# Four-layer image network: selective scan, line propagation, gated and deformable convolution

A Trainium2 kernel in raw Bass, and a series of changes to it. Each change is traced through the code, then its result is given.

The kernel keeps eight images of 128 channels in SBUF as `G.X` and works on them in place, layer by layer, with group normalisation scales computed from `G.stats`. `layer0` is a selective scan over chunks of 512 pixels, `layer1` carries lines across the image in four directions, `layer2` is a gated convolution, and `layer3` is a deformable convolution that gathers corner values from a table in DRAM by indirect DMA. Each `nc.Block()` gives every engine its own program, and semaphores order the engines within it. Many semaphores in `layer0` and `layer3` receive a credit of 32 from SP, so that waits for a count of the previous round can be written without a special case for the first round. `apart` puts a semaphore increment between a wait and the instruction that follows it.

## The inputs

The reference program's inputs, by name, type and shape:

~~~text
x: float32 [8, 128, 64, 64]
L0_conv_conv_w: float32 [64, 64, 3, 3]
L0_conv_conv_b: float32 [64]
L0_conv_expand_w: float32 [64, 128]
L0_conv_concat_w: float32 [128, 64]
L0_conv_concat_b: float32 [64]
L0_conv_ln_g: float32 [64]
L0_conv_ln_b: float32 [64]
L0_conv_in_w: float32 [64, 256]
L0_conv_in_b: float32 [256]
L0_conv_conv1d_w: float32 [3, 128]
L0_conv_conv1d_b: float32 [128]
L0_conv_xproj_w: float32 [128, 36]
L0_conv_dt_w: float32 [4, 128]
L0_conv_dt_b: float32 [128]
L0_conv_A_log: float32 [128, 16]
L0_conv_D_ssm: float32 [128]
L0_conv_out_w: float32 [128, 64]
L0_conv_out_b: float32 [64]
L1_conv_w_down: float32 [128, 128, 9]
L1_conv_w_up: float32 [128, 128, 9]
L1_conv_w_right: float32 [128, 128, 9]
L1_conv_w_left: float32 [128, 128, 9]
L2_conv_w1: float32 [128, 128, 5, 1]
L2_conv_w3: float32 [128, 1, 3, 1]
L2_conv_w4: float32 [128, 3, 1, 8]
L3_conv_offset_w: float32 [27, 128, 3, 3]
L3_conv_offset_b: float32 [27]
L3_conv_dcn_w: float32 [128, 128, 3, 3]
L3_conv_dcn_b: float32 [128]
L3_conv_gamma: float32 [128]
L3_conv_beta: float32 [128]
~~~

## The kernel

This version passes the check below. Parts that the changes do not touch are left out, as marked.

~~~python
from contextlib import ExitStack
import concourse.bass as bass
import numpy as np
from concourse import mybir
F32 = mybir.dt.float32
F32R = mybir.dt.float32r
U32 = mybir.dt.uint32
ALU = mybir.AluOpType
ACT = mybir.ActivationFunctionType
AX_X = mybir.AxisListType.X
P = 128
B, H, W = 8, 64, 64
HW = H * W
CH = 512
NCH = HW // CH
ROWS = CH // W
HALF = 64
NS = 16
PADH, PADW = 3, 2
HP, WP = H + 2 * PADH, W + 2 * PADW
TAPS = 9
CREDIT = 32
def after(eng, sem, k, lag=0):
    eng.wait_ge(sem, k + (1 + CREDIT - lag))
def apart(eng, passed):
    eng.sem_inc(passed, 1)
def host_constants():
    ident = np.eye(P, dtype=np.float32)
    group_mean = np.kron(np.eye(P // 4), np.full((4, 4), 0.25)).astype(np.float32)
    mean64 = np.zeros((P, P), np.float32)
    mean64[:HALF, :] = 1.0 / HALF
    centre = np.zeros((P, P), np.float32)
    centre[:HALF, :HALF] = np.eye(HALF) - 1.0 / HALF
    pick = np.zeros((P, 32), np.float32)
    for k in range(64):
        pick[k, k % 32] = 1.0
    small = np.concatenate([ident, group_mean, mean64, centre, pick], axis=1)
    p = np.arange(P)
    base = np.zeros((P, 2, NCH, TAPS, 4), np.float32)
    for t in range(HW // P):
        for k in range(TAPS):
            base[:, 0, t // 4, k, t % 4] = 2 * t + p // W + k // 3
            base[:, 1, t // 4, k, t % 4] = p % W + k % 3
    return small, base.reshape(P, -1)
def group_norm_scales(nc, ctx_outer, G):
    with ExitStack() as ctx:
        def sem(name):
            return ctx.enter_context(nc.semaphore(f"{name}_{G.tag}"))
        tag = G.tag
        mv = ctx.enter_context(nc.sbuf_tensor(f"gn_mv{tag}", [P, B, 2], F32))
        moments = ctx.enter_context(nc.sbuf_tensor(f"gn_moments{tag}", [P, 2, B], F32))
        mean = ctx.enter_context(nc.sbuf_tensor(f"gn_mean{tag}", [P, 2, B], F32))
        var = ctx.enter_context(nc.sbuf_tensor(f"gn_var{tag}", [P, B], F32))
        ps = ctx.enter_context(nc.psum_tensor(f"gn_ps{tag}", [P, 2, B], F32))
# ... lines 55 to 77 left out
            def _(pe):
                pe.wait_ge(s_step, B + 3)
                nc.tensor.matmul(ps[:].rearrange("p a b -> p (a b)"), G.group_mean, moments[:].rearrange("p a b -> p (a b)"),
                                 start=True, stop=True).then_inc(s_ps, 1)
            @block.scalar
            def _(act):
                act.wait_ge(s_step, B + 6)
                nc.scalar.activation(mv[:, :, 0], mean[:, 1, :], ACT.Sqrt, bias=G.eps5[:, 0:1]).then_inc(s_std, 1)
def load_image_and_statistics(nc, G, x_dram):
    with ExitStack() as ctx:
        s_x = [ctx.enter_context(nc.semaphore(f"x_landed{b}")) for b in range(B)]
        s_c = ctx.enter_context(nc.semaphore("constants_landed"))
        s_st = ctx.enter_context(nc.semaphore("load_stats_done"))
        with nc.Block() as block:
            @block.sync
            def _(sp):
                sp.dma_start(G.small[:], G.d["small"]).then_inc(s_c, 16)
                for b in range(B):
                    sp.dma_start(G.X[:, b, :], x_dram[b]).then_inc(s_x[b], 16)
                sp.wait_ge(s_c, 16)
            @block.vector
            def _(dve):
                nc.vector.memset(G.eps5[:], 1e-5).then_inc(s_st, 1)
                for b in range(B):
                    dve.wait_ge(s_x[b], 16)
                    for c in range(NCH):
                        nc.vector.bn_stats(G.stats[:, b, c, :], G.X[:, b, c * CH:(c + 1) * CH]).then_inc(s_st, 1)
                dve.wait_ge(s_st, 1 + B * NCH)
def layer1(nc, G):
    NI, PAD = 2, TAPS // 2
    with ExitStack() as ctx:
        def sb(name, shape, dt=F32):
            return ctx.enter_context(nc.sbuf_tensor(name, shape, dt))
        def sem(name):
            return ctx.enter_context(nc.semaphore(name))
        S = sb("prop_S", [P, 4, H, W])
        wt = sb("prop_w", [P, 2, TAPS * P])
        cur = sb("prop_cur", [P, 2, 2, NI, W + 2 * PAD])
        ps = [ctx.enter_context(nc.psum_tensor(f"prop_ps{s}", [P, NI, W], F32)) for s in range(2)]
        s_zero, s_norm, s_w = sem("p_borders_zero"), sem("p_S_normed"), [sem("p_w0"), sem("p_w1")]
        s_conv = [sem("p_conv0"), sem("p_conv1")]
        s_line = [sem("p_line0"), sem("p_line1")]
        s_kept = [sem("p_kept0"), sem("p_kept1")]
        s_stat = sem("p_stats")
        XV = G.X[:].rearrange("p b (h w) -> p b h w", h=H)
        names = ["w_down", "w_up", "w_right", "w_left"]
        def line(buf, d, b0, s, idx):
            lo = b0 + NI * s
            if d < 2:
                return buf[:, lo:lo + NI, idx, :]
            return buf[:, lo:lo + NI, :, idx]
        def place(d, t):
            return t if d % 2 == 0 else t * -1 + (H - 1)
        with nc.Block() as block:
            @block.sync
            def _(sp):
                for a in range(2):
                    for d in range(4):
                        D = 4 * a + d
                        if D >= 2:
                            for s in range(2):
                                sp.wait_ge(s_conv[s], (H - 1) * (D - 1))
                        sp.dma_start(wt[:, D % 2, :], G.d[names[d]]).then_inc(s_w[D % 2], 16)
            @block.scalar
            def _(act):
                for a in range(2):
                    if a:
                        for s in range(2):
                            act.wait_ge(s_line[s], H * 4 * a)
                    for k in range(4):
                        b = 4 * a + k
                        act.activation(S[:, k, :, :], XV[:, b, :, :], ACT.Identity, bias=G.shift[:, b:b + 1],
                                       scale=G.rstd[:, b:b + 1]).then_inc(s_norm, 1)
                    act.wait_ge(s_norm, 4 * (a + 1))
                    for d in range(3):
# ... lines 153 to 162 left out
            def _(pool):
                pool.memset(cur[:].rearrange("p a b c d -> p (a b c d)"), 0.0).then_inc(s_zero, 1)
                for a in range(2):
                    d = 3
                    m0 = H * (4 * a + d)
                    def add(t, turn):
                        for s in range(2):
                            pool.wait_ge(s_line[s], m0 + t + 1)
                            xl = line(XV, d, 4 * a, s, place(d, t))
                            pool.tensor_tensor(xl, xl, cur[:, s, turn, :, PAD:PAD + W], ALU.add).then_inc(s_kept[s], 1)
                    for s in range(2):
                        pool.wait_ge(s_kept[s], m0)
                    pool.wait_ge(s_norm, 4 * (a + 1))
                    with pool.Fori(0, H // 2) as j:
                        add(2 * j, 0)
                        add(2 * j + 1, 1)
            @block.tensor
            def _(pe):
                for a in range(2):
                    for d in range(4):
                        D = 4 * a + d
                        m0 = H * D
                        pe.wait_ge(s_w[D % 2], 16 * (D // 2 + 1))
                        def conv(t, turn):
                            for s in range(2):
                                pe.wait_ge(s_line[s], m0 + t)
                                for k in range(TAPS):
                                    mm = pe.matmul(ps[s][:], wt[:, D % 2, k * P:(k + 1) * P],
                                                   cur[:, s, 1 - turn, :, k:k + W], start=(k == 0), stop=(k == TAPS - 1))
                                mm.then_inc(s_conv[s], 1)
                        with pe.Fori(0, H // 2 - 1) as j:
                            conv(2 * j + 1, 1)
                            conv(2 * j + 2, 0)
                        conv(H - 1, 1)
            @block.vector
            def _(dve):
                dve.wait_ge(s_zero, 1)
                for a in range(2):
                    dve.wait_ge(s_norm, 4 * (a + 1))
                    for d in range(4):
                        D = 4 * a + d
# ... lines 204 to 214 left out
                        if D == 0:
                            for s in range(2):
                                dve.wait_ge(s_conv[s], 1)
                                dve.scalar_tensor_tensor(cur[:, s, 1, :, PAD:PAD + W], ps[s][:], 0.0,
                                                         line(S, d, 0, s, place(d, 1)), ALU.max, ALU.add).then_inc(s_line[s], 1)
                        else:
                            step(1, 1)
                        with dve.Fori(0, H // 2 - 1) as j:
# ... lines 223 to 226 left out
                    for b in range(4 * a, 4 * a + 4):
                        for c in range(NCH):
                            dve.bn_stats(G.stats[:, b, c, :], G.X[:, b, c * CH:(c + 1) * CH]).then_inc(s_stat, 1)
                dve.wait_ge(s_stat, B * NCH)
def layer2(nc, G, x3_dram):
    K1, K3, GT = 5, 3, 3
    K7 = K1 + K3 - 1
    with ExitStack() as ctx:
        def sb(name, shape, dt=F32):
            return ctx.enter_context(nc.sbuf_tensor(name, shape, dt))
        def sem(name):
            return ctx.enter_context(nc.semaphore(name))
# ... lines 239 to 248 left out
        ps3 = ctx.enter_context(nc.psum_tensor("l2_ps3", [P, 2, CH], F32))
        ps4 = ctx.enter_context(nc.psum_tensor("l2_ps4", [P, 2, CH], F32))
# ... lines 251 to 253 left out
        XV = G.X[:].rearrange("p b (h w) -> p b h w", h=H)
        with nc.Block() as block:
            @block.sync
            def _(sp):
                sp.dma_start(w1[:], G.d["l2_w1"]).then_inc(s_ld, 16)
                sp.dma_start(w3[:].rearrange("p a o -> p (a o)"), G.d["l2_w3"].to_broadcast([P, K3 * P])).then_inc(s_ld, 16)
                sp.dma_start(w4g[:], G.d["l2_w4"]).then_inc(s_ld, 16)
                with sp.Fori(0, B) as b:
                    sp.wait_ge(s_x, b * NCH + NCH)
                    sp.dma_start(x3_dram[b], G.X[:, b, :]).then_inc(s_out, 16)
                sp.wait_ge(s_out, 16 * B)
            @block.gpsimd
            def _(pool):
# ... lines 267 to 275 left out
                for j in range(K7):
                    first = True
                    for a in range(K3):
                        if 0 <= j - a < K1:
                            dst = w7[:, j, :] if first else tmp[:]
                            done(pool.tensor_tensor(dst, w1[:, j - a, :], w3[:, a, :], ALU.mult))
                            if not first:
# ... lines 283 to 287 left out
                for k in range(GT):
                    done(pool.tensor_copy(w4[:, k, :].rearrange("p (r g) -> p r g", g=8),
                                          w4g[:, k:k + 1, :].to_broadcast([P, P // 8, 8])))
                pool.sem_inc(s_w, 100)
                with pool.Fori(0, B) as b:
                    for c in range(NCH):
# ... lines 294 to 346 left out
            def _(dve):
                for b in range(B):
                    for c in range(NCH):
                        g = b * NCH + c
                        dve.wait_ge(s_t3, g + 1)
                        dve.wait_ge(s_gate, g + 1)
                        if g >= 2:
                            dve.wait_ge(s_x, g - 1)
                        dve.tensor_tensor(prod[:, c % 2, :], ps3[:, c % 2, :], gate[:, c % 2, :], ALU.mult).then_inc(s_prod, 1)
                        if g >= 1:
                            bb, cc = (g - 1) // NCH, (g - 1) % NCH
                            dve.wait_ge(s_x, g)
                            dve.bn_stats(G.stats[:, bb, cc, :], G.X[:, bb, cc * CH:(cc + 1) * CH]).then_inc(s_st, 1)
                dve.wait_ge(s_x, B * NCH)
                dve.bn_stats(G.stats[:, B - 1, NCH - 1, :], G.X[:, B - 1, (NCH - 1) * CH:]).then_inc(s_st, 1)
                dve.wait_ge(s_st, B * NCH)
def layer0_weights(nc, G, T):
    with ExitStack() as ctx:
        def sb(name, shape, dt=F32):
            return ctx.enter_context(nc.sbuf_tensor(name, shape, dt))
# ... lines 367 to 374 left out
        ps = ctx.enter_context(nc.psum_tensor("w_ps", [P, 8, P], F32))
        s_zero, s_ld, s_mm, s_v = [ctx.enter_context(nc.semaphore(f"w0_{n}")) for n in ("zero", "landed", "products", "made")]
        concat_b, ln_g, ln_b, out_b, d_ssm = (cols[:, k:k + 1] for k in range(5))
        c1w = cols[:, 5:8]
        with nc.Block() as block:
            @block.gpsimd
            def _(pool):
                for t in (T.conv, folded, in_raw, cols, T.bc, T.out, T.fin_b, T.dt_b):
                    flat = t[:] if len(t.shape) == 2 else t[:].rearrange("p a b -> p (a b)")
                    pool.memset(flat, 0.0).then_inc(s_zero, 1)
                pool.memset(T.one[:], 1.0).then_inc(s_zero, 1)
            @block.sync
            def _(sp):
                sp.wait_ge(s_zero, 9)
                loads = [(expand[:], "expand_wT"), (concat[:], "concat_w"), (in_raw[0:HALF, :], "in_w"),
                         (concat_b[0:HALF, :], "concat_b"), (ln_g[0:HALF, :], "ln_g"), (ln_b[0:HALF, :], "ln_b"),
                         (out_b[0:HALF, :], "out_b"), (d_ssm, "D_ssm"), (c1w, "conv1d_w"), (T.conv1d_b[:], "conv1d_b"),
                         (xproj[:], "xproj_w"), (xdt[:], "xproj_dtT"), (dtw[:], "dt_w"), (T.dt_b[:], "dt_b"),
                         (T.A[:], "A_log"), (T.out[:, 0:HALF], "out_w"), (T.in_b[:], "in_b"),
                         (T.conv[HALF:P, :, HALF:P], "conv_w"), (T.fin_b[HALF:P, :], "conv_b"),
                         (T.fin_b[0:HALF, :], "concat_b")]
                for dst, name in loads:
                    sp.dma_start(dst, G.d[name]).then_inc(s_ld, 16)
                sp.wait_ge(s_ld, 16 * len(loads))
                sp.sem_inc(s_ld, 1000)
            @block.tensor
            def _(pe):
                pe.wait_ge(s_ld, 1000)
                pe.matmul(ps[0:HALF, 0, 0:HALF], concat[:], expand[:], start=True, stop=True).then_inc(s_mm, 1)
                pe.matmul(ps[0:HALF, 4, 0:HALF], expand[:], concat[:], start=True, stop=True).then_inc(s_mm, 1)
                pe.wait_ge(s_v, 2)
                pe.matmul(ps[:, 0, :], folded[:], G.centre, start=True, stop=True).then_inc(s_mm, 1)
                pe.matmul(ps[:, 4, 0:1], G.centre, concat_b, start=True, stop=True).then_inc(s_mm, 1)
                pe.wait_ge(s_v, 4)
                pe.matmul(ps[:, 0, :], xdt[:], dtw[:], start=True, stop=True).then_inc(s_mm, 1)
                for h in range(2):
                    pe.matmul(ps[:, 4, h:h + 1], in_raw[:, h * P:(h + 1) * P], ln_b, start=True, stop=True).then_inc(s_mm, 1)
            @block.scalar
            def _(act):
                act.wait_ge(s_ld, 1000)
                act.activation(T.A[:], T.A[:], ACT.Exp).then_inc(s_zero, 1)
            @block.vector
            def _(dve):
# ... lines 418 to 434 left out
                dve.tensor_tensor(T.fin_b[0:HALF, :], T.fin_b[0:HALF, :], out_b[0:HALF, :], ALU.add).then_inc(s_v, 1)
                dve.wait_ge(s_zero, 10)
                dve.tensor_scalar(T.A[:], T.A[:], -1.0, None, ALU.mult).then_inc(s_v, 1)
                dve.wait_ge(s_v, 16)
def layer0(nc, G):
    with ExitStack() as ctx:
        def sb(name, shape, dt=F32):
            return ctx.enter_context(nc.sbuf_tensor(name, shape, dt))
# ... lines 443 to 469 left out
        state = sb("m_state", [P, NS])
        pf = [ctx.enter_context(nc.psum_tensor(f"m_pf{i}", [P, CH], F32)) for i in range(2)]
        pB = ctx.enter_context(nc.psum_tensor("m_pB", [P, 2, CH], F32))
        pC = ctx.enter_context(nc.psum_tensor("m_pC", [P, 2, CH], F32))
        pY = ctx.enter_context(nc.psum_tensor("m_pY", [P, CH], F32))
        pO = ctx.enter_context(nc.psum_tensor("m_pO", [P, CH], F32))
        XV = G.X[:].rearrange("p b (h w) -> p b h w", h=H)
        class s:
            pass
        credited = []
        def sem(name):
            q = ctx.enter_context(nc.semaphore("m_" + name))
            credited.append(q)
            return q
        s.p1, s.tc, s.sq, s.var, s.lnv, s.rstd, s.u = (sem(n) for n in ("p1", "tc", "sq", "var", "lnv", "rstd", "u"))
        s.halo, s.xs, s.z, s.xse, s.sz, s.cv, s.xc = (sem(n) for n in ("halo", "xs", "z", "xse", "sz", "cv", "xc"))
        s.dtp, s.bc, s.xb, s.abs, s.e, s.ln, s.bhi, s.blo = (sem(n) for n in ("dtp", "bc", "xb", "abs", "e", "ln", "bhi", "blo"))
        s.r1, s.r2, s.r3, s.dt, s.dtx = (sem(n) for n in ("rest1", "rest2", "rest3", "dt", "dtx"))
        s.dterm, s.y, s.out, s.fin, s.add, s.st = (sem(n) for n in ("dterm", "y", "out", "fin", "add", "stats"))
        s.B, s.C, s.dA, s.U, s.S, s.HC, s.state = (sem(n) for n in ("B", "C", "dA", "U", "S", "HC", "state"))
        s.pair, s.sum = sem("pair"), sem("sum")
        s.zero, s.xn, s.border = sem("zero"), sem("xn"), sem("border")
        s.passed = ctx.enter_context(nc.semaphore("m_waits_passed"))
        PE_AT = {0: ["centre"], 1: ["variance"], 5: ["scan input"], 6: ["gate input"], 7: ["convolve"], 9: ["project"]}
        ACT_AT = {0: ["centre"], 2: ["deviation"], 5: ["scan input"], 7: ["silu"], 9: ["dt argument"], 10: ["round B, C"],
                  11: ["log"]}
        POOL_AT = {3: ["normalise"], 4: ["halo"], 13: ["softplus"], 15: ["dt * x"]}
        DVE_AT = {11: ["rest of B, C"], 12: ["softplus"], 15: ["dt"]}
        CONV_AT = {8: 1, 10: 1, 11: 2, 12: 1, 13: 2, 14: 1, 15: 1}
        SUM_AT = {5: 0, 6: 1, 8: 2, 10: 3, 12: 4, 14: 5}
        LATE_SUM_AT = {0: 6, 2: 7}
        def front_pe(b, g, par, what, rows):
            pe = nc.tensor
            if what == "centre":
                after(pe, s.xn, b)
                after(pe, s.blo, g, 1)
                pe.matmul(pf[0][:].rearrange("p (h w) -> p h w", w=W), T.centred[:], rows,
                          start=True, stop=True).then_inc(s.p1, 1)
            if what == "variance":
                after(pe, s.sq, g)
                after(pe, s.xb, g, 1)
                pe.matmul(pf[1][:], G.mean64, sq[:], start=True, stop=True).then_inc(s.var, 1)
            if what == "scan input":
                after(pe, s.u, g)
                pe.matmul(pf[0][:], T.inw[:, 0:P], tc[:], start=True, stop=True).then_inc(s.xs, 1)
# ... lines 515 to 588 left out
        def front_dve(g, par, what):
# ... lines 590 to 598 left out
            if what == "dt":
# ... lines 600 to 602 left out
                dve.scalar_tensor_tensor(dt[:, par, :], tc[:], 0.0, rest[:], ALU.max, ALU.add).then_inc(s.dt, 1)
        def image(eng, at, start, chunk, front, finish):
            with eng.Fori(0, B) as b:
                start(b)
                for n in range(NS):
                    for what in at.get(n, ()):
                        front(b, b * NCH, 0, 0, what)
                def one(c, par, prev, has_next):
                    def next_front(n):
                        for what in at.get(n, ()) if has_next else ():
                            front(b, b * NCH + c + 1, c + 1, 1 - par, what)
                    chunk(b, b * NCH + c, c, par, prev, next_front)
                one(0, 0, False, True)
                with eng.Fori(0, NCH // 2 - 1) as j:
                    one(2 * j + 1, 1, True, True)
                    one(2 * j + 2, 0, True, True)
                one(NCH - 1, 1, True, False)
                finish(b, b * NCH + NCH - 1, NCH - 1, 1)
        with nc.Block() as block:
            @block.sync
            def _(sp):
                for q in credited:
                    sp.sem_inc(q, CREDIT)
            @block.tensor
            def _(pe):
                def rows(c, dy, dx):
                    return xn[:, bass.ds(c * ROWS + (PADH + dy), ROWS), PADW + dx:PADW + dx + W]
                def front(b, g, c, par, what):
                    front_pe(b, g, par, what, rows(c, 0, 0))
# ... lines 632 to 678 left out
            def _(act):
                def start(b):
                    after(act, s.border, 0)
                    after(act, s.out, b * NCH, 1)
                    act.activation(xn[:, PADH:PADH + H, PADW:PADW + W], XV[:, b, :, :], ACT.Identity,
                                   bias=G.shift[:, bass.ds(b, 1)], scale=G.rstd[:, bass.ds(b, 1)]).then_inc(s.xn, 1)
                def result(b, g, c, par):
                    after(act, s.out, g)
                    after(act, s.add, g, 1)
                    act.activation(fin[:], pO[:], ACT.Relu, bias=T.fin_b[:, 0:1]).then_inc(s.fin, 1)
                def chunk(b, g, c, par, prev, next_front):
                    for n in range(NS):
                        m = NS * g + n
                        if n == 0:
                            after(act, s.dt, g)
                        after(act, s.S, m, 4)
                        act.activation(dA[:, n % 4, :], dt[:, par, :], ACT.Exp, scale=T.A[:, n:n + 1]).then_inc(s.dA, 1)
                        if prev and n == 5:
                            result(b, g - 1, c, par)
                        next_front(n)
                image(act, ACT_AT, start, chunk, lambda b, g, c, par, what: front_act(g, par, what), result)
            @block.gpsimd
            def _(pool):
                pool.memset(xn[:].rearrange("p a b -> p (a b)"), 0.0).then_inc(s.border, 1)
                def start(b):
                    after(pool, s.S, b * NCH * NS, 1)
                    after(pool, s.state, b * NCH * NS, 1)
                    apart(pool, s.passed)
                    pool.memset(state[:], 0.0).then_inc(s.zero, 1)
                    after(pool, s.cv, b * NCH, 1)
                    after(pool, s.xse, b * NCH, 1)
                    after(pool, s.halo, b * NCH, 1)
                    apart(pool, s.passed)
                    pool.memset(xs[:, CH:CH + 2], 0.0).then_inc(s.zero, 1)
                def add_pair(g, k):
                    after(pool, s.HC, NS * g + 2 * k + 1)
                    after(pool, s.sum, 8 * g + k, 2)
                    pool.tensor_tensor(hs[:, k % 2, :], hc[:, (2 * k) % 4, :], hc[:, (2 * k + 1) % 4, :],
                                       ALU.add).then_inc(s.pair, 1)
                def result(b, g, c, par):
                    after(pool, s.fin, g)
                    xg = XV[:, b, bass.ds(c * ROWS, ROWS), :]
                    pool.tensor_tensor(xg, xg, fin[:].rearrange("p (h w) -> p h w", w=W), ALU.add).then_inc(s.add, 1)
                def chunk(b, g, c, par, prev, next_front):
                    for n in range(NS):
                        m = NS * g + n
                        if n % 2 == 0 and n:
                            add_pair(g, n // 2 - 1)
                        after(pool, s.S, m)
                        last = hb[:, n % 4, CH - 1:CH]
                        pool.tensor_tensor(state[:, n:n + 1], last, T.one[:], ALU.mult).then_inc(s.state, 1)
                        if prev and n == 6:
                            result(b, g - 1, c - 1, par)
                        next_front(n)
                    add_pair(g, NS // 2 - 1)
                image(pool, POOL_AT, start, chunk, lambda b, g, c, par, what: front_pool(b, g, par, what), result)
# ... lines 735 to 776 left out
                def finish(b, g, c, par):
                    gated(g, par)
                    statistics(b, c, g)
                image(dve, DVE_AT, lambda b: after(dve, s.zero, 2 * b + 1), chunk, lambda b, g, c, par, what: front_dve(g, par, what), finish)
                after(dve, s.st, B * NCH - 1)
def layer3(nc, G, x3_dram, out):
    E = W + 1
    NT = CH // P
    NG = TAPS * NT
    RING = 9
    NM = 13
    NO = 3 * TAPS
    FIRST = 20
    NCLEAR = -(-E // RING)
    TAB_DMA = 8 * 16
    with ExitStack() as ctx:
        def sb(name, shape, dt=F32):
            return ctx.enter_context(nc.sbuf_tensor(name, shape, dt))
        def sem(name):
            return ctx.enter_context(nc.semaphore(name))
        def bank(name, shape):
            return ctx.enter_context(nc.psum_tensor(name, shape, F32))
        table = nc.dram_tensor("corner_table", (2, E, E, 4 * P), F32).ap()
# ... lines 800 to 803 left out
        vecs = sb("d_vecs", [P, 3])
        s_const, s_zero, s_border = sem("d_constants"), sem("d_zeros"), sem("d_border_zeroed")
        with ExitStack() as ctx2:
            def sb2(name, shape, dt=F32):
                return ctx2.enter_context(nc.sbuf_tensor(name, shape, dt))
# ... lines 809 to 814 left out
            I = sb2("d_I", [P, 2, NG], mybir.dt.int32)
            WT = sb2("d_WT", [P, 2, 2, NG])
            J = sb2("d_J", [P, NG])
            tb = sb2("d_table_base", [P, 1])
            IDX = sb2("d_idx", [P, 2 * NCH, NG], U32)
            W4 = sb2("d_w4", [P, 2 * NCH, NG * 4])
            idx_now = sb2("d_idx_now", [P, NG], U32)
            w_now = sb2("d_w_now", [P, NG * 4])
            ring = sb2("d_ring", [P, RING, 4 * P])
            R = sb2("d_mix", [P, 3, NT, P])
            samp = sb2("d_samp", [P, 3, CH])
            ps_off = ctx2.enter_context(nc.psum_tensor("d_ps_off", [NO, CH], F32))
            ps_tab = ctx2.enter_context(nc.psum_tensor("d_ps_tab", [P, NT, P], F32))
            ps_om = ctx2.enter_context(nc.psum_tensor("d_ps_om", [P, NT, NO], F32))
            ps_s = [ctx2.enter_context(nc.psum_tensor(f"d_ps_s{i}", [P, NT, P], F32)) for i in range(3)]
            ps_out = ctx2.enter_context(nc.psum_tensor("d_ps_out", [P, CH], F32))
            s_offs = sem("d_offsets_out")
            s_omT = sem("d_offsets_turned")
            s_tabT = sem("d_table_turned")
            s_tT = sem("d_table_tile_out")
            s_tab = sem("d_table_stored")
            s_math = sem("d_index_steps")
            s_mix = sem("d_mix_steps")
            s_turn = sem("d_samples_turned")
            s_samp = sem("d_samples_out")
            s_dcn = sem("d_taps_summed")
            s_out = sem("d_output_kept")
            s_xn, s_xc, s_conv, s_mask = sem("d_xn_ready"), sem("d_xc_ready"), sem("d_offsets_summed"), sem("d_mask")
            s_wnow, s_inow, s_r0, s_st = sem("d_w_now"), sem("d_idx_now"), sem("d_corner0"), sem("d_stats")
            s_passed, s_passed_dve = sem("d_waits_passed"), sem("d_waits_passed_dve")
            s_clear = sem("d_second_table_cleared")
            s_land = [sem(f"d_landed{i}") for i in range(RING)]
            s_tb = sem("d_table_base_set")
            XV = G.X[:].rearrange("p b (h w) -> p b h w", h=H)
            def passes(eng, body, head=None):
                if head:
                    head(0, None)
                with eng.Fori(0, NCH) as c:
                    body(0, None, c)
                with eng.Fori(1, B) as p:
                    if head:
                        head(p, p - 1)
                    with eng.Fori(0, NCH) as c:
                        body(p, p - 1, c)
                if head:
                    head(None, B - 1)
                with eng.Fori(0, NCH) as c:
                    body(None, B - 1, c)
            def mixed(m):
                return 3 * (m - m % 2) + 4 + m % 2 + 1
            with nc.Block() as block:
                @block.sync
                def _(sp):
                    for dst, n in ((base[:].rearrange("p a c k -> p (a c k)"), "base"), (off_w[:], "off_w"),
                                   (off_b[:], "off_b"), (dcn_w[:], "dcn_w"), (vecs[:, 0:1], "dcn_b"),
                                   (vecs[:, 1:2], "gamma"), (vecs[:, 2:3], "beta")):
                        sp.dma_start(dst, G.d[n]).then_inc(s_const, 16)
                    for s in (s_offs, s_omT, s_tabT, s_tT, s_tab, s_math, s_mix, s_turn, s_samp, s_dcn, s_out):
                        sp.sem_inc(s, CREDIT)
                    sp.wait_ge(s_const, 16 * 7)
                @block.gpsimd
                def _(pool):
                    pool.memset(xn[:].rearrange("p h w -> p (h w)"), 0.0).then_inc(s_zero, 1)
                    pool.memset(tb[:], 0.0).then_inc(s_zero, 1)
                    pool.memset(ring[:].rearrange("p r e -> p (r e)"), 0.0).then_inc(s_zero, 1)
                    pool.wait_ge(s_zero, 3)
            with nc.Block() as block:
                @block.sync
                def _(sp):
# ... lines 884 to 891 left out
                    def store(pT, pG, c):
                        if pT is None:
                            return
                        gT = NCH * pT + c
                        sp.wait_ge(s_tT, gT + (1 + CREDIT))
# ... lines 897 to 900 left out
                                    dst = table[pT % 2, bass.ds(ROWS * c + (yy + 1 - dy), NT, 2), 1 - dx:1 - dx + W,
                                                slot * P:(slot + 1) * P].rearrange("q x c -> x q c")
                                    sp.dma_start(dst, tT[yy * W:(yy + 1) * W, :, :]).then_inc(s_tab, 16)
                    def second_table(pT, pG):
                        if pT is not None and pG is not None:
                            sp.wait_ge(s_clear, 16 * NCLEAR)
                    passes(sp, store, second_table)
                    sp.wait_ge(s_tab, TAB_DMA * NCH * B + CREDIT)
                @block.gpsimd
                def _(pool):
                    flat = table.rearrange("a y x e -> (a y x) e")
                    for x0 in range(0, E, RING):
                        n = min(RING, E - x0)
                        pool.dma_start(table[1, :, x0:x0 + n, :], ring[0:E, 0:n, :]).then_inc(s_clear, 16)
                    def gather(pT, pG, c):
                        if pG is None:
                            return
                        gG = NCH * pG + c
                        pool.wait_ge(s_math, NM * gG + (NM + CREDIT))
                        for m in range(NG):
                            if m in (0, FIRST):
                                lo, hi = (0, FIRST) if m == 0 else (FIRST, NG)
                                apart(pool, s_passed)
                                pool.tensor_copy(idx_now[:, lo:hi], IDX[:, gG % (2 * NCH), lo:hi]).then_inc(s_inow, 1)
                                pool.wait_ge(s_inow, 2 * gG + (1 if m == 0 else 2))
                            pool.wait_ge(s_mix, 3 * NG * gG + (mixed(m + NG - RING) - 3 * NG + CREDIT))
                            apart(pool, s_passed)
                            pool.indirect_dma_start(
                                out=ring[:, m % RING, :], out_offset=None, in_=flat,
                                in_offset=bass.IndirectOffsetOnAxis(ap=idx_now[:, m:m + 1], axis=0),
                            ).then_inc(s_land[m % RING], 16)
                    def whole_table(pT, pG):
                        if pG is not None:
                            pool.wait_ge(s_clear, 16 * NCLEAR)
                            pool.wait_ge(s_tab, TAB_DMA * NCH * pG + (TAB_DMA * NCH + CREDIT))
                            apart(pool, s_passed)
                    passes(pool, gather, whole_table)
                @block.scalar
                def _(act):
                    def norm(pT, pG):
                        if pT is None:
                            return
                        act.activation(xn[:, PADH:PADH + H, PADW:PADW + W], XV[:, pT, :, :], ACT.Identity,
                                       bias=G.shift[:, bass.ds(pT, 1)], scale=G.rstd[:, bass.ds(pT, 1)]).then_inc(s_xn, 1)
                    def chunk(pT, pG, c):
                        doT, doG = pT is not None, pG is not None
                        if doT:
                            gT = NCH * pT + c
                        if doG:
                            gG = NCH * pG + c
                        def keep_samples(k):
                            act.wait_ge(s_turn, NG * gG + (NT * (k + 1) + CREDIT))
                            act.wait_ge(s_dcn, TAPS * gG + (k - 3 + 1 + CREDIT))
                            act.activation(samp[:, k % 3, :], ps_s[k % 3][:].rearrange("p t c -> p (t c)"),
                                           ACT.Copy).then_inc(s_samp, 1)
                        for k in range(TAPS):
                            if doG:
                                if k == 0:
# ... lines 959 to 1026 left out
                                if k == 1:
                                    pe.wait_ge(s_xc, gT + 1)
                                    pe.wait_ge(s_tT, gT + CREDIT)
                                    for t in range(NT):
                                        pe.matmul(ps_tab[:, t, :], xc[:, t * P:(t + 1) * P], G.ident, start=True,
                                                  stop=True).then_inc(s_tabT, 1)
                                if k == 6:
                                    pe.wait_ge(s_offs, gT + (1 + CREDIT))
                                    pe.wait_ge(s_math, NM * gT + CREDIT)
                                    for t in range(NT):
                                        pe.matmul(ps_om[:, t, :], om_s[:, t * P:(t + 1) * P], G.ident[0:NO, 0:NO],
                                                  start=True, stop=True).then_inc(s_omT, 1)
                        if doG:
                            contract(TAPS - 1)
                    passes(pe, chunk)
                @block.vector
                def _(dve):
                    def next_table(pT, pG):
                        if pT is not None and pG is not None:
                            dve.wait_ge(s_math, NM * NCH * pT + CREDIT)
                            dve.tensor_scalar(tb[:], tb[:], -1.0, float(E * E), ALU.mult, ALU.add).then_inc(s_tb, 1)
                            dve.wait_ge(s_tb, pT)
                            apart(dve, s_passed_dve)
                    def indices(pT, gT, c):
                        step = 0
                        def do(make):
                            nonlocal step
                            dve.wait_ge(s_math, NM * gT + (step + CREDIT))
                            make().then_inc(s_math, 1)
                            step += 1
                        slot = gT % (2 * NCH)
                        dve.wait_ge(s_mask, gT + 1)
                        do(lambda: dve.tensor_tensor(V[:].rearrange("p a (k t) -> p a k t", t=NT),
                                                     ps_om[:, :, 0:2 * TAPS].rearrange("p t (k a) -> p a k t", a=2),
                                                     base[:, :, c, :].rearrange("p a (k t) -> p a k t", t=NT), ALU.add))
                        do(lambda: dve.tensor_scalar(V[:], V[:], 0.0, float(H + 1), ALU.max, ALU.min))
                        do(lambda: dve.tensor_copy(I[:], V[:]))
                        do(lambda: dve.tensor_copy(F[:], I[:]))
                        do(lambda: dve.tensor_tensor(T1[:], F[:], V[:], ALU.is_gt))
                        do(lambda: dve.tensor_tensor(F[:], F[:], T1[:], ALU.subtract))
                        do(lambda: dve.tensor_scalar(F[:], F[:], float(H), None, ALU.min))
                        do(lambda: dve.tensor_tensor(WT[:, :, 1, :], V[:], F[:], ALU.subtract))
                        do(lambda: dve.tensor_scalar(WT[:, :, 0, :], WT[:, :, 1, :], -1.0, 1.0, ALU.mult, ALU.add))
                        do(lambda: dve.scalar_tensor_tensor(J[:], F[:, 0, :], float(E), F[:, 1, :], ALU.mult, ALU.add))
                        do(lambda: dve.tensor_scalar(IDX[:, slot, :], J[:], tb[:, 0:1], None, ALU.add))
# ... lines 1072 to 1078 left out
                    def chunk(pT, pG, c):
# ... lines 1080 to 1088 left out
                        for k in range(TAPS):
                            if doG:
                                for t in range(0, NT, 2):
                                    first = 3 * (NT * k + t)
                                    for corner in range(1, 4):
                                        for j in range(2):
                                            m = NT * k + t + j
                                            if corner == 1:
                                                dve.wait_ge(s_r0, NG * gG + (m + 1))
                                            else:
                                                dve.wait_ge(s_mix, 3 * NG * gG + (first + 2 * (corner - 2) + j + 1 + CREDIT))
                                            dve.scalar_tensor_tensor(
# ... lines 1101 to 1110 left out
        HB = HW // 2
# ... lines 1112 to 1140 left out
            def _(act):
                act.wait_ge(s_step, 1)
                act.activation(std[:], mv[:, 1:2], ACT.Sqrt, bias=G.eps5[:, 0:1]).then_inc(s_std, 1)
                act.wait_ge(s_step, 5)
                for n in range(2 * B):
                    b, h = n // 2, n % 2
                    if n >= 2:
                        act.wait_ge(s_y, n - 1)
                    act.activation(z[:, n % 2, :], G.X[:, b, h * HB:(h + 1) * HB], ACT.Identity,
                                   bias=shift[:, 0:1], scale=scale[:, 0:1]).then_inc(s_z, 1)
            @block.gpsimd
            def _(pool):
                for n in range(2 * B):
                    b, h = n // 2, n % 2
                    if n >= 4:
                        pool.wait_ge(s_sum, n - 3)
                    pool.dma_start(x3[:, n % 4, :], x3_dram[b][:, h * HB:(h + 1) * HB]).then_inc(s_x3[n % 4], 16)
            @block.sync
            def _(sp):
                for n in range(2 * B):
                    b, h = n // 2, n % 2
                    sp.wait_ge(s_sum, n + 1)
                    sp.dma_start(out[b][:, h * HB:(h + 1) * HB], G.X[:, b, h * HB:(h + 1) * HB]).then_inc(s_stored, 16)
                sp.wait_ge(s_stored, 16 * 2 * B)
def build_program(nc, d, out):
# ... lines 1166 to 1168 left out
    x3 = nc.dram_tensor("x3_scratch", (B, P, HW), F32).ap()
    with ExitStack() as ctx:
        def sb(name, shape, dt=F32):
            return ctx.enter_context(nc.sbuf_tensor(name, shape, dt))
# ... lines 1173 to 1189 left out
def lay_out(i):
    def c(a):
        return np.ascontiguousarray(a)
    small, base = host_constants()
    o = {"x": c(i["x"].reshape(B, P, HW)), "small": small, "base": base}
# ... lines 1195 to 1221 left out
    for n in ("dcn_b", "gamma", "beta"):
        o[n] = c(i[f"L3_conv_{n}"].reshape(P, 1))
    return o
def kernel(**inputs):
    import concourse.bacc as _bacc
# ... lines 1227 to 1229 left out
    d = {k: nc.dram_tensor(f"in_{k}", a.shape, mybir.dt.from_np(a.dtype), kind="ExternalInput").ap()
         for k, a in arrays.items()}
    out = nc.dram_tensor("out_dram", (B, P, HW), F32, kind="ExternalOutput").ap()
    build_program(nc, d, out)
    r = _run(nc, [{f"in_{k}": a for k, a in arrays.items()}], core_ids=[0])
    return r.results[0]["out_dram"].reshape(B, P, H, W)
~~~

## The check

Each version is built for the chip and then run in the instruction-level simulator with its race detector on. The run must end, and the outputs must be finite and agree with the reference within bounds. A version can fail by a data race (a PSUM bank conflict among them), a semaphore race, a deadlock, NaN or inf, wrong values, a read of memory that it has not written, or a refusal by the build. The simulator fills memory that was never written with NaN and refuses most reads of bytes that still belong to an earlier tile.

## Change 1, to the kernel above

~~~diff
--- before.py
+++ after.py
@@ -118,7 +118,7 @@
         s_conv = [sem("p_conv0"), sem("p_conv1")]
         s_line = [sem("p_line0"), sem("p_line1")]
         s_kept = [sem("p_kept0"), sem("p_kept1")]
-        s_stat = sem("p_stats")
+        s_stat, s_half = sem("p_stats"), sem("p_half")
         XV = G.X[:].rearrange("p b (h w) -> p b h w", h=H)
         names = ["w_down", "w_up", "w_right", "w_left"]
         def line(buf, d, b0, s, idx):
@@ -127,7 +127,7 @@
                 return buf[:, lo:lo + NI, idx, :]
             return buf[:, lo:lo + NI, :, idx]
         def place(d, t):
-            return t if d % 2 == 0 else t * -1 + (H - 1)
+            return t if d % 2 == 0 else (H - 1) - t
         with nc.Block() as block:
             @block.sync
             def _(sp):
@@ -924,7 +924,7 @@
                                 pool.tensor_copy(idx_now[:, lo:hi], IDX[:, gG % (2 * NCH), lo:hi]).then_inc(s_inow, 1)
                                 pool.wait_ge(s_inow, 2 * gG + (1 if m == 0 else 2))
                             pool.wait_ge(s_mix, 3 * NG * gG + (mixed(m + NG - RING) - 3 * NG + CREDIT))
-                            apart(pool, s_passed)
+                            apart(pool, s_zero)
                             pool.indirect_dma_start(
                                 out=ring[:, m % RING, :], out_offset=None, in_=flat,
                                 in_offset=bass.IndirectOffsetOnAxis(ap=idx_now[:, m:m + 1], axis=0),
~~~

The change creates an unused semaphore `s_half` in `layer1`, writes the reversed index in `place` as `(H - 1) - t`, and has `apart` increment `s_zero` instead of `s_passed` before each indirect DMA in `gather`. Two things are to be checked: whether `place` yields the same line for a `Fori` expression `t` as before, and whether no wait on `s_zero` depends on a count these increments alter.

GpSimdE calls `add(2 * j, 0)` and `add(2 * j + 1, 1)` with `d = 3` and `j` from 0 to 31, so `t` runs from 0 to 63. The kernel already combines loop values with integers on either side and with a minus: `2 * j`, `p - 1`, `t * -1 + (H - 1)`. Both forms of the index have factor -1 on `t` and constant 63. `line` therefore takes columns 63 down to 0 of `XV`, as required.

The three memsets of `layer3` bring `s_zero` to 3, and `pool.wait_ge(s_zero, 3)` ends GpSimdE's part of the first block. `gather` stands in the second block, behind that wait in the same engine's program. It adds 36 per chunk over 64 chunks, which takes the count from 3 to 2307, all from GpSimdE. The wait is past before the first of these, and a `wait_ge` for 3 stays met as the count rises. The `sem_inc` still stands between the wait on `s_mix` and the DMA. `s_half` only occupies one semaphore.

Verdict: it passes the check.

Result: the version passed the check.

## Change 2, to the kernel above

~~~diff
--- before.py
+++ after.py
@@ -920,7 +920,7 @@
                         for m in range(NG):
                             if m in (0, FIRST):
                                 lo, hi = (0, FIRST) if m == 0 else (FIRST, NG)
-                                apart(pool, s_passed)
+                                apart(pool, s_zero)
                                 pool.tensor_copy(idx_now[:, lo:hi], IDX[:, gG % (2 * NCH), lo:hi]).then_inc(s_inow, 1)
                                 pool.wait_ge(s_inow, 2 * gG + (1 if m == 0 else 2))
                             pool.wait_ge(s_mix, 3 * NG * gG + (mixed(m + NG - RING) - 3 * NG + CREDIT))
@@ -933,7 +933,7 @@
                         if pG is not None:
                             pool.wait_ge(s_clear, 16 * NCLEAR)
                             pool.wait_ge(s_tab, TAB_DMA * NCH * pG + (TAB_DMA * NCH + CREDIT))
-                            apart(pool, s_passed)
+                            apart(pool, s_zero)
                     passes(pool, gather, whole_table)
                 @block.scalar
                 def _(act):
@@ -1046,7 +1046,7 @@
                             dve.wait_ge(s_math, NM * NCH * pT + CREDIT)
                             dve.tensor_scalar(tb[:], tb[:], -1.0, float(E * E), ALU.mult, ALU.add).then_inc(s_tb, 1)
                             dve.wait_ge(s_tb, pT)
-                            apart(dve, s_passed_dve)
+                            apart(dve, s_zero)
                     def indices(pT, gT, c):
                         step = 0
                         def do(make):
~~~

The change makes three `apart` calls in `layer3` increment `s_zero`: before the `idx_now` copy and in `whole_table` on GpSimdE, and in `next_table` on VectorE. Two things are to be checked: whether `s_zero` can take increments from GpSimdE and VectorE without their order mattering to any wait, and whether the wait for the three memsets on `s_zero` is over before any of these increments can run.

GpSimdE adds to `s_zero` twice per chunk before the `idx_now` copy, 128 times over 64 chunks, and once in `whole_table` for each `pG` from 0 to 7. VectorE adds in `next_table` where both `pT` and `pG` exist, which `eng.Fori(1, B)` makes seven times. With the three memsets the sum is 146 in every interleaving. The wait is `pool.wait_ge(s_zero, 3)`, and a count of 3 or more keeps it met. Once it is past, the order between the two engines decides nothing.

That wait closes GpSimdE's part of the first `nc.Block()`, and all the new increments stand in the second. For GpSimdE program order puts them behind it. For VectorE the block's end does so: the kernel uses it as a join of the engines, as in `layer1`, where ScalarE's first activations read `G.X` without a wait although GpSimdE wrote it in an earlier block. All three memsets are counted before either engine adds.

Verdict: it passes the check.

Result: the version passed the check.

## Change 3, on top of change 2

This one passes the check and is taken as given; a later change starts from it.

~~~diff
--- before.py
+++ after.py
@@ -920,7 +920,7 @@
                         for m in range(NG):
                             if m in (0, FIRST):
                                 lo, hi = (0, FIRST) if m == 0 else (FIRST, NG)
-                                apart(pool, s_zero)
+                                apart(pool, s_passed)
                                 pool.tensor_copy(idx_now[:, lo:hi], IDX[:, gG % (2 * NCH), lo:hi]).then_inc(s_inow, 1)
                                 pool.wait_ge(s_inow, 2 * gG + (1 if m == 0 else 2))
                             pool.wait_ge(s_mix, 3 * NG * gG + (mixed(m + NG - RING) - 3 * NG + CREDIT))
~~~

## Change 4, on top of change 1

~~~diff
--- before.py
+++ after.py
@@ -22,8 +22,8 @@
 CREDIT = 32
 def after(eng, sem, k, lag=0):
     eng.wait_ge(sem, k + (1 + CREDIT - lag))
-def apart(eng, passed):
-    eng.sem_inc(passed, 1)
+def apart(eng, sem):
+    eng.wait_ge(sem, 1)
 def host_constants():
     ident = np.eye(P, dtype=np.float32)
     group_mean = np.kron(np.eye(P // 4), np.full((4, 4), 0.25)).astype(np.float32)
@@ -489,7 +489,6 @@
         s.B, s.C, s.dA, s.U, s.S, s.HC, s.state = (sem(n) for n in ("B", "C", "dA", "U", "S", "HC", "state"))
         s.pair, s.sum = sem("pair"), sem("sum")
         s.zero, s.xn, s.border = sem("zero"), sem("xn"), sem("border")
-        s.passed = ctx.enter_context(nc.semaphore("m_waits_passed"))
         PE_AT = {0: ["centre"], 1: ["variance"], 5: ["scan input"], 6: ["gate input"], 7: ["convolve"], 9: ["project"]}
         ACT_AT = {0: ["centre"], 2: ["deviation"], 5: ["scan input"], 7: ["silu"], 9: ["dt argument"], 10: ["round B, C"],
                   11: ["log"]}
@@ -703,12 +702,12 @@
                 def start(b):
                     after(pool, s.S, b * NCH * NS, 1)
                     after(pool, s.state, b * NCH * NS, 1)
-                    apart(pool, s.passed)
+                    apart(pool, s.border)
                     pool.memset(state[:], 0.0).then_inc(s.zero, 1)
                     after(pool, s.cv, b * NCH, 1)
                     after(pool, s.xse, b * NCH, 1)
                     after(pool, s.halo, b * NCH, 1)
-                    apart(pool, s.passed)
+                    apart(pool, s.border)
                     pool.memset(xs[:, CH:CH + 2], 0.0).then_inc(s.zero, 1)
                 def add_pair(g, k):
                     after(pool, s.HC, NS * g + 2 * k + 1)
@@ -841,7 +840,6 @@
             s_out = sem("d_output_kept")
             s_xn, s_xc, s_conv, s_mask = sem("d_xn_ready"), sem("d_xc_ready"), sem("d_offsets_summed"), sem("d_mask")
             s_wnow, s_inow, s_r0, s_st = sem("d_w_now"), sem("d_idx_now"), sem("d_corner0"), sem("d_stats")
-            s_passed, s_passed_dve = sem("d_waits_passed"), sem("d_waits_passed_dve")
             s_clear = sem("d_second_table_cleared")
             s_land = [sem(f"d_landed{i}") for i in range(RING)]
             s_tb = sem("d_table_base_set")
@@ -920,7 +918,7 @@
                         for m in range(NG):
                             if m in (0, FIRST):
                                 lo, hi = (0, FIRST) if m == 0 else (FIRST, NG)
-                                apart(pool, s_passed)
+                                apart(pool, s_zero)
                                 pool.tensor_copy(idx_now[:, lo:hi], IDX[:, gG % (2 * NCH), lo:hi]).then_inc(s_inow, 1)
                                 pool.wait_ge(s_inow, 2 * gG + (1 if m == 0 else 2))
                             pool.wait_ge(s_mix, 3 * NG * gG + (mixed(m + NG - RING) - 3 * NG + CREDIT))
@@ -933,7 +931,7 @@
                         if pG is not None:
                             pool.wait_ge(s_clear, 16 * NCLEAR)
                             pool.wait_ge(s_tab, TAB_DMA * NCH * pG + (TAB_DMA * NCH + CREDIT))
-                            apart(pool, s_passed)
+                            apart(pool, s_zero)
                     passes(pool, gather, whole_table)
                 @block.scalar
                 def _(act):
@@ -1046,7 +1044,7 @@
                             dve.wait_ge(s_math, NM * NCH * pT + CREDIT)
                             dve.tensor_scalar(tb[:], tb[:], -1.0, float(E * E), ALU.mult, ALU.add).then_inc(s_tb, 1)
                             dve.wait_ge(s_tb, pT)
-                            apart(dve, s_passed_dve)
+                            apart(dve, s_zero)
                     def indices(pT, gT, c):
                         step = 0
                         def do(make):
~~~

The change turns `apart` from a semaphore increment into a wait for 1, passes it `s.border` in `layer0` and `s_zero` in `layer3`, and deletes the `passed` semaphores. Two things are to be checked: whether a wait in `apart` separates the preceding waits from the next instruction, and whether `s.border` and `s_zero` are sure to reach 1 without needing anything behind those waits.

For `b = 0`, `start` on GpSimdE waits for 32 on `s.S` and 32 on `s.state`, then in `apart` for 1 on `s.border`, and then comes `pool.memset(state[:], 0.0)`. All three waits stand before the memset in program order, so it cannot start before they pass. What decides is the count on `s.border`.

In `layer3`, `s_zero` is 3 when the first block ends, so a wait for 1 is met there. In `layer0`, `sem("border")` puts `s.border` into `credited`. It gets 1 when the memset of `xn` completes, and 32 from SP's `sp.sem_inc(q, CREDIT)`. Those two are on different engines and no wait stands between them. The wait for 1 is met by the memset alone at 1, or by SP alone at 32.

It is sure to reach 1, but either of two unordered increments can release it, and the race detector refuses that at the first `apart`. No data depend on which of the two it is: the memset of `state` needs neither event, and ScalarE's wait for 33 still needs both.

Verdict: it fails with a semaphore race.

Result: the version failed with a semaphore race.

~~~text
SemaphoreRace: Pool (I-1729) waits for semaphore $161 m_border >= 1, which can be met by Pool (I-1714) (incremented it to 1) and also by SP (I-340) (incremented it to 33): on hardware the wait may pass after either.
~~~

## Change 5, on top of change 1

This one passes the check and is taken as given; a later change starts from it.

~~~diff
--- before.py
+++ after.py
@@ -924,7 +924,7 @@
                                 pool.tensor_copy(idx_now[:, lo:hi], IDX[:, gG % (2 * NCH), lo:hi]).then_inc(s_inow, 1)
                                 pool.wait_ge(s_inow, 2 * gG + (1 if m == 0 else 2))
                             pool.wait_ge(s_mix, 3 * NG * gG + (mixed(m + NG - RING) - 3 * NG + CREDIT))
-                            apart(pool, s_zero)
+                            apart(pool, s_passed)
                             pool.indirect_dma_start(
                                 out=ring[:, m % RING, :], out_offset=None, in_=flat,
                                 in_offset=bass.IndirectOffsetOnAxis(ap=idx_now[:, m:m + 1], axis=0),
~~~

## Change 6, on top of change 2

~~~diff
--- before.py
+++ after.py
@@ -118,7 +118,7 @@
         s_conv = [sem("p_conv0"), sem("p_conv1")]
         s_line = [sem("p_line0"), sem("p_line1")]
         s_kept = [sem("p_kept0"), sem("p_kept1")]
-        s_stat = sem("p_stats")
+        s_stat, s_half = sem("p_stats"), sem("p_half")
         XV = G.X[:].rearrange("p b (h w) -> p b h w", h=H)
         names = ["w_down", "w_up", "w_right", "w_left"]
         def line(buf, d, b0, s, idx):
@@ -127,7 +127,7 @@
                 return buf[:, lo:lo + NI, idx, :]
             return buf[:, lo:lo + NI, :, idx]
         def place(d, t):
-            return t if d % 2 == 0 else t * -1 + (H - 1)
+            return t if d % 2 == 0 else (H - 1) - t
         with nc.Block() as block:
             @block.sync
             def _(sp):
@@ -489,7 +489,6 @@
         s.B, s.C, s.dA, s.U, s.S, s.HC, s.state = (sem(n) for n in ("B", "C", "dA", "U", "S", "HC", "state"))
         s.pair, s.sum = sem("pair"), sem("sum")
         s.zero, s.xn, s.border = sem("zero"), sem("xn"), sem("border")
-        s.passed = ctx.enter_context(nc.semaphore("m_waits_passed"))
         PE_AT = {0: ["centre"], 1: ["variance"], 5: ["scan input"], 6: ["gate input"], 7: ["convolve"], 9: ["project"]}
         ACT_AT = {0: ["centre"], 2: ["deviation"], 5: ["scan input"], 7: ["silu"], 9: ["dt argument"], 10: ["round B, C"],
                   11: ["log"]}
@@ -703,12 +702,12 @@
                 def start(b):
                     after(pool, s.S, b * NCH * NS, 1)
                     after(pool, s.state, b * NCH * NS, 1)
-                    apart(pool, s.passed)
+                    apart(pool, s.border)
                     pool.memset(state[:], 0.0).then_inc(s.zero, 1)
                     after(pool, s.cv, b * NCH, 1)
                     after(pool, s.xse, b * NCH, 1)
                     after(pool, s.halo, b * NCH, 1)
-                    apart(pool, s.passed)
+                    apart(pool, s.border)
                     pool.memset(xs[:, CH:CH + 2], 0.0).then_inc(s.zero, 1)
                 def add_pair(g, k):
                     after(pool, s.HC, NS * g + 2 * k + 1)
@@ -841,7 +840,6 @@
             s_out = sem("d_output_kept")
             s_xn, s_xc, s_conv, s_mask = sem("d_xn_ready"), sem("d_xc_ready"), sem("d_offsets_summed"), sem("d_mask")
             s_wnow, s_inow, s_r0, s_st = sem("d_w_now"), sem("d_idx_now"), sem("d_corner0"), sem("d_stats")
-            s_passed, s_passed_dve = sem("d_waits_passed"), sem("d_waits_passed_dve")
             s_clear = sem("d_second_table_cleared")
             s_land = [sem(f"d_landed{i}") for i in range(RING)]
             s_tb = sem("d_table_base_set")
@@ -924,7 +922,7 @@
                                 pool.tensor_copy(idx_now[:, lo:hi], IDX[:, gG % (2 * NCH), lo:hi]).then_inc(s_inow, 1)
                                 pool.wait_ge(s_inow, 2 * gG + (1 if m == 0 else 2))
                             pool.wait_ge(s_mix, 3 * NG * gG + (mixed(m + NG - RING) - 3 * NG + CREDIT))
-                            apart(pool, s_passed)
+                            apart(pool, s_zero)
                             pool.indirect_dma_start(
                                 out=ring[:, m % RING, :], out_offset=None, in_=flat,
                                 in_offset=bass.IndirectOffsetOnAxis(ap=idx_now[:, m:m + 1], axis=0),
~~~

The change adds an unused `s_half`, rewrites the index in `place`, deletes the `passed` semaphores, and moves their remaining `apart` increments to `s.border` in `layer0` and `s_zero` in `layer3`. Two things are to be checked: whether ScalarE's wait on `s.border` can pass only after the memset of `xn` has completed, and whether `s_zero` may be incremented by GpSimdE and VectorE without their order mattering.

ScalarE's `after(act, s.border, 0)` waits for 33, meant as SP's credit of 32 plus 1 from the memset of `xn`. Now both `apart` calls of `start` also add 1 to `s.border`. For `b = 0` the waits before them ask for 32 on `s.S`, `s.state`, `s.cv`, `s.xse` and `s.halo`, which SP's credit alone supplies. The memset is not awaited. The Trainium skill's page "PSUM — Partial Sum Buffer" says that a sequencer instruction waits only for the dispatch of earlier instructions, so `sem_inc` can run while the memset is still writing.

SP's 32 and the first `apart` make 33 without the memset. ScalarE's `after(act, s.out, b * NCH, 1)` is met by credit too, so it can write the inside of `xn` while GpSimdE is still zeroing it.

On `s_zero`, the wait for 3 ends with the first block, and every `apart` of `layer3` stands in the second, behind the join at the block's end. Order between GpSimdE and VectorE is free there. The fault is the semaphore race on `s.border`.

Verdict: it fails with a semaphore race.

Result: the version failed with a semaphore race.

~~~text
SemaphoreRace: Activation (I-10577) waits for semaphore $161 m_border >= 33, which can be met by Pool (I-1714) (incremented it to 1), SP (I-340) (incremented it to 34) and also by Pool (I-1728) (incremented it to 2), SP (I-340) (incremented it to 34), Pool (I-1735) (incremented it to 35): on hardware the wait may pass after either.
~~~

## Change 7, on top of change 3

~~~diff
--- before.py
+++ after.py
@@ -924,7 +924,7 @@
                                 pool.tensor_copy(idx_now[:, lo:hi], IDX[:, gG % (2 * NCH), lo:hi]).then_inc(s_inow, 1)
                                 pool.wait_ge(s_inow, 2 * gG + (1 if m == 0 else 2))
                             pool.wait_ge(s_mix, 3 * NG * gG + (mixed(m + NG - RING) - 3 * NG + CREDIT))
-                            apart(pool, s_passed)
+                            apart(pool, s_zero)
                             pool.indirect_dma_start(
                                 out=ring[:, m % RING, :], out_offset=None, in_=flat,
                                 in_offset=bass.IndirectOffsetOnAxis(ap=idx_now[:, m:m + 1], axis=0),
@@ -933,7 +933,7 @@
                         if pG is not None:
                             pool.wait_ge(s_clear, 16 * NCLEAR)
                             pool.wait_ge(s_tab, TAB_DMA * NCH * pG + (TAB_DMA * NCH + CREDIT))
-                            apart(pool, s_zero)
+                            apart(pool, s_passed)
                     passes(pool, gather, whole_table)
                 @block.scalar
                 def _(act):
@@ -1046,7 +1046,7 @@
                             dve.wait_ge(s_math, NM * NCH * pT + CREDIT)
                             dve.tensor_scalar(tb[:], tb[:], -1.0, float(E * E), ALU.mult, ALU.add).then_inc(s_tb, 1)
                             dve.wait_ge(s_tb, pT)
-                            apart(dve, s_zero)
+                            apart(dve, s_passed_dve)
                     def indices(pT, gT, c):
                         step = 0
                         def do(make):
~~~

The change makes `apart` increment `s_zero` before each indirect DMA in `gather`, and returns the calls in `whole_table` and `next_table` to `s_passed` and `s_passed_dve`. Two things are to be checked: whether every wait on `s_zero` is over before `gather` begins to increment it, and whether each of `s_zero`, `s_passed` and `s_passed_dve` is incremented in these loops by one engine alone.

The three memsets of `layer3` each add 1 to `s_zero`, and `pool.wait_ge(s_zero, 3)` stands after them in GpSimdE's part of the first block. `gather` belongs to GpSimdE's part of the second block, so its first `apart(pool, s_zero)` follows that wait in one program. When it runs, the count is 3 and the wait is past. The 36 increments per chunk then take it to 2307 over 64 chunks, and a `wait_ge` for 3 remains met at every value on the way.

In the loops, `s_zero` is now incremented by `gather` only, on GpSimdE. `s_passed` gets 2 per chunk before the `idx_now` copies and 8 in `whole_table`, 136 in all, again on GpSimdE. `s_passed_dve` gets 7 from `next_table`, on VectorE. Each semaphore thus rises in the order of one engine's program, with no interleaving to choose from. Every `apart` is still a `sem_inc`, and the data waits on `s_mix`, `s_tab` and `s_tb` keep their counts.

Verdict: it passes the check.

Result: the version passed the check.

## Change 8, on top of change 5

~~~diff
--- before.py
+++ after.py
@@ -708,7 +708,7 @@
                     after(pool, s.cv, b * NCH, 1)
                     after(pool, s.xse, b * NCH, 1)
                     after(pool, s.halo, b * NCH, 1)
-                    apart(pool, s.passed)
+                    apart(pool, s.border)
                     pool.memset(xs[:, CH:CH + 2], 0.0).then_inc(s.zero, 1)
                 def add_pair(g, k):
                     after(pool, s.HC, NS * g + 2 * k + 1)
~~~

The change makes the second `apart` call in GpSimdE's `start` in `layer0` increment `s.border` instead of `s.passed`, before the memset of the last two columns of `xs`. Two things are to be checked: whether the waits before that call can pass for the first image only in an order that keeps `state` and `xs` safe, and whether ScalarE's wait on `s.border` still implies that the memset of `xn` has completed.

For `b = 0` the waits between the two `apart` calls are on `s.cv`, `s.xse` and `s.halo`, each for 0 + 1 + 32 - 1 = 32, which SP's credit meets alone. Both memsets of `start`, of `state` and of the last columns of `xs`, add to `s.zero`. VectorE begins an image with `after(dve, s.zero, 2 * b + 1)`, a wait for 34, which is the credit and both memsets. The change does not touch that order.

`s.border` is in `credited`, so it gets 32 from SP and 1 when the memset of `xn` completes. `after(act, s.border, 0)` waits for 33. Now the second `apart` adds 1 as well. It is a sequencer instruction, and the Trainium skill's page "PSUM — Partial Sum Buffer" says that such an instruction follows the dispatch of earlier ones, not their completion.

SP's 32 and this 1 make 33 while the memset is still running. ScalarE's wait on `s.out` is also met by credit, so its activation can write `xn` under a memset that then zeroes the values: a semaphore race.

Verdict: it fails with a semaphore race.

Result: the version failed with a semaphore race.

~~~text
SemaphoreRace: Activation (I-10577) waits for semaphore $161 m_border >= 33, which can be met by Pool (I-1714) (incremented it to 1), SP (I-340) (incremented it to 33) and also by SP (I-340) (incremented it to 33), Pool (I-1735) (incremented it to 34): on hardware the wait may pass after either.
~~~
